# A change to a kernel

A Trainium2 kernel in raw Bass. Each change is traced through the code before it is run; then its result is given, and at the end why.

## The inputs

From the reference program:

~~~python
kernel_name = 'mk_adj_resnorm_d1_adj_128_269211'
_drawn_inputs = setup_inputs
def setup_inputs(seed: int = 0):
    np.random.seed(seed)
    _w = jnp.asarray
    def _rec_inputs():
        import jax
        import jax.numpy as jnp
        _gk = jax.random.key(seed)
        x = -9.806e-05 + 1 * jax.random.normal(jax.random.fold_in(_gk, 1), (8192, 128), jnp.float32)
        _a = jax.random.bernoulli(jax.random.fold_in(_gk, 2), 0.00390625, (8192, 8192))
        _a = jnp.logical_or(_a, jnp.eye(8192, dtype=bool))
        _af = _a.astype(jnp.float32)
        _af = _af * jax.random.uniform(jax.random.fold_in(_gk, 3), (8192, 8192), jnp.float32, 0.05, 1)
        adj = _af
        return x, adj
    x, adj = _rec_inputs()
    def _L0_gnn_setup():
        import jax, jax.numpy as jnp
        import numpy as np
        def _lap_mul(A, x):
            d = 1.0 / jnp.sqrt(jnp.sum(A, axis=-1))
            return d[:, None] * (A @ (d[:, None] * x))
        key = jax.random.key(seed)
        k1, k2, k3, k4, k5, k6 = jax.random.split(key, 6)
        N, D_IN, D_OUT = (4096, 128, 128)
        x = jax.random.normal(k1, (N, D_IN), dtype=jnp.float32)
        A = jax.random.uniform(k2, (N, N), dtype=jnp.float32)
        s1 = 1.0 / np.sqrt(D_IN)
        W1 = jax.random.uniform(k3, (D_IN, D_OUT), minval=-s1, maxval=s1, dtype=jnp.float32)
        b1 = jax.random.uniform(k4, (D_OUT,), minval=-s1, maxval=s1, dtype=jnp.float32)
        W2 = jax.random.uniform(k5, (D_IN, D_OUT), minval=-s1, maxval=s1, dtype=jnp.float32)
        b2 = jax.random.uniform(k6, (D_OUT,), minval=-s1, maxval=s1, dtype=jnp.float32)
        return {'x': x, 'A': A, 'W1': W1, 'b1': b1, 'W2': W2, 'b2': b2, 'sigma': 1, 'k': 4}
    _L0_gnn_all = _L0_gnn_setup()
    _L0_gnn_in = {k: v for k, v in _L0_gnn_all.items() if k in ('W1', 'b1', 'W2', 'b2', )}
    del _L0_gnn_all
    return {
        "x": x,
        "adj": adj,
        "L0_gnn_W1": _L0_gnn_in["W1"],
        "L0_gnn_b1": _L0_gnn_in["b1"],
        "L0_gnn_W2": _L0_gnn_in["W2"],
        "L0_gnn_b2": _L0_gnn_in["b2"],
    }
def setup_inputs(seed=0):
    import zlib
    import numpy as np
    out = dict(_drawn_inputs(seed))
    spreads = {}
    factors = {}
    for name, (base, spread) in spreads.items():
        noise = np.random.default_rng([zlib.crc32(name.encode()), seed]).standard_normal(out[name].shape)
        drawn = base * np.exp(spread * noise) if base else spread * noise
        out[name] = jnp.asarray(drawn.astype(out[name].dtype))
    for name, factor in factors.items():
        out[name] = (out[name] * factor).astype(out[name].dtype)
    return out
~~~

## The kernel

This version passes the check below. Parts that the changes do not touch are left out, as marked.

~~~python
import itertools
import numpy as np
import concourse.bass as bass
from concourse import mybir
from contextlib import ExitStack
F32 = mybir.dt.float32
F32R = mybir.dt.float32r
U32 = mybir.dt.uint32
ALU = mybir.AluOpType
ACT = mybir.ActivationFunctionType
AX = mybir.AxisListType.X
N, D, P = 8192, 128, 128
T = N // P
BC = 512
B = N // BC
TB = BC // P
KNN, TOP = 4, 8
GT = 8
G = T // GT
HB = 9
EC = 2 * BC
NE = N // EC
SQH = B // 2
SLOTS_A, SLOTS_B = 14, 4
SLOTS_2, SLOTS_X = 6, 2
SLOTS_END = (0, 1, 2, 3, SLOTS_2, SLOTS_2 + B // TB)
SLOTS_Y = {16: 2 * B // 4, 17: 3 * B // 4}
X_FROM = {14: 2 * B // 4, 15: 3 * B // 4}
STREAM_END = 12
ORDER_2 = (0, B - 1, B - 2) + tuple(range(1, B - 2))
YB = 7
SUMS_EARLY = 2
STEP_2 = 3
LOW_AT = 10
ROW_BANKS = (2, 0, 3)
DEFER = (0, 1, 2, 3, 4, 4, 4, 3, 1, 0, 0, 0, 0, 0, 0, 0)
AHEAD = 3
RAW_T = 6
BY_POOL = 2
RESTS = 2
LIGHTS, HEAVIES = range(HB), range(HB, B)
LAST = (G - 1) * GT // TB
FIN = (0, 1, 9, 2, 10, 3, 11, 4, 5, 12, 6, 7, 13, 8, 14, 15)
FIN_AT = (22, 28, 34, 41, 48, 55, 62, 69, 76, 83, 90, 97, 103, 109, 115, 123)
OPEN_T, SUM_AFTER, ACC_AT = 6, 4, (9, 20, 40)
SLOT = TB * BC
PT = 2
PIECE = PT * BC
PIECES = GT // PT
PRE = GT // 2
ROWS_X, XH = (10, 11, 12), PRE * 2 // TB
ROWS_0 = (*range(HB), *ROWS_X)
RAW, SPLIT, BANKS = 3, 2, 2
SEEDED = (3, 4, 5, 6, 7, 2)
PLAIN_TILES = 2
ON_POOL = tuple(k for k in range(HB * (GT // 2)) if k % 3 == 2 or 31 <= k)
LN_EPS, D2_EPS, SLOPE = 1e-5, 1e-10, 0.1
C_ID, C_WIN = 0, P
WIN = P + 2 * (SQH - 1)
C_E = C_WIN + WIN
C_MASK = C_E + SQH * P
C_ALL = C_MASK + 2
def constants():
    c = np.zeros((P, C_ALL), np.float32)
    c[:, C_ID:C_ID + P] = np.eye(P)
    c[:, C_WIN + 2 * (SQH - 1):C_WIN + 2 * SQH] = -0.5
    for k in range(SQH):
        c[2 * k:2 * k + 2, C_E + k * P:C_E + (k + 1) * P] = 1.0
    c[0::2, C_MASK] = 1.0
    c[1::2, C_MASK + 1] = 1.0
    return c
def held(b):
    return range(b - DEFER[b], b)
# ... lines 74 to 88 left out
        late = [] if b == 0 else [(b - 1, b - 1)] + [(r, b - 1) for r in reversed(held(b - 1))]
        products.append([(b, q) for q in on_arrival[:ahead]] + late + [(b, q) for q in on_arrival[ahead:]])
# ... lines 91 to 93 left out
def first_h(b):
    return LAST if b in LIGHTS else XH if b in ROWS_X else 0
# ... lines 96 to 107 left out
def build(nc, x, at, W1, b1, W2, b2, consts, out, xs_dram, xh_dram, xl_dram, acc_dram):
# ... lines 109 to 149 left out
    with ctx:
        top_of = {"next": -(-nc.sbuf_base // 64) * 64}
        def sb(name, shape, dt=F32, at=None):
            if at is None:
                at = top_of["next"]
                top_of["next"] += -(-int(np.prod(shape[1:])) * 4 // 64) * 64
            top_of[name] = at
            return nc.alloc_sbuf_tensor_at(name, shape, dt, offset=at)
        def sem(name):
            return ctx.enter_context(nc.semaphore(name))
# ... lines 160 to 201 left out
        ah = sb("ah", [P, SPLIT, PT, BC], F32R, at=over)
        al = sb("al", [P, SPLIT, PT, BC], F32R, at=over + SPLIT * PIECE * 4)
        xgh = sb("xgh", [P, GT, D], F32R, at=over + 2 * SPLIT * PIECE * 4)
# ... lines 205 to 209 left out
        def cut(n):
            at_[0] += n
            return R2[:, at_[0] - n:at_[0]]
        xg = cut(GT * D).rearrange("p (j d) -> p j d", j=GT)
        flush = cut(BC)
# ... lines 215 to 220 left out
        sidx = cut(T * KNN).bitcast(U32).rearrange("p (t m) -> p t m", t=T)
        assert at_[0] + GT * D <= N
        xgl = sb("xgl", [P, GT, D], F32R, at=top_of["R2"] + 4 * at_[0])
        acc_x2 = sb("acc_x2", [P, len(ROWS_X) - 1, BC], at=top_of["xgl"])
        acc_x = [R2[:, HB * BC:(HB + 1) * BC]] + [acc_x2[:, i] for i in range(len(ROWS_X) - 1)]
        xsh = sb("xsh", [P, T, D], F32R, at=top_of["zh"])
        xsl = sb("xsl", [P, T, D], F32R, at=top_of["zl"])
# ... lines 228 to 240 left out
        def low_tile(t):
            return xsl[:, t] if t < (G - 2) * GT else xsh[:, t + GT]
# ... lines 243 to 263 left out
        PS = ctx.enter_context(nc.psum_tensor("PS", [P, 8, BC], F32))
# ... lines 265 to 316 left out
        prodb = sem("prodb")
        flushed = sem("flushed")
        s_split = sem("s_split")
# ... lines 320 to 324 left out
        xgh_ok = sem("xgh_ok")
# ... lines 326 to 358 left out
        def hold(eng):
            eng.sem_inc(gate, 1)
        def bcast(ap, n):
            return ap.unsqueeze(len(ap.shape)).to_broadcast(list(ap.shape) + [n])
# ... lines 363 to 381 left out
        assert max(prod_at[r, q] for r, q in flat if q < 2 * TB) <= prod_at[B - 1, 2 * TB - 1]
# ... lines 383 to 389 left out
        CHAIN = 9
        def is_seeded(first, j, c):
            return c in SEEDED and not (first and j < PLAIN_TILES)
        def pair(first, j, c):
            k = c % 2 if first and j == 0 else c % 3
            return PS[:, (0, 2, 6)[k]:(0, 2, 6)[k] + 2]
        def count(g):
            return NP0 if is_first(g) else NP
        def pieces_before(g):
            return 0 if is_first(g) else NP * g + (NP0 - NP)
        def following(g, k):
            return (g, k + 1) if k + 1 < count(g) else (g + 1, 0)
# ... lines 402 to 413 left out
        def wait_rounded(eng, g, k):
            if on_pool(g, k):
                eng.wait_ge(rounded_pool, rounds_before(g) + rounds(g, k) + 1)
            else:
                eng.wait_ge(rounded, act_rounds_before(g) + k - rounds(g, k) + 1)
        def is_first(n):
            return isinstance(n, int) and n == 0
# ... lines 421 to 435 left out
                eng.wait_ge(yf_light, n_light[f])
            else:
                eng.wait_ge(yf_heavy, n_heavy[f])
        NP, NP0, LATE, LATE_IN, GAP = HB * PIECES, len(ROWS_0) * PIECES, 10, 18, 7
        EARLY_AT = (PRE + 2) * NE + GAP
        early, late = NP - LATE, LATE
        turn = [[[] for _ in range(NE)] for _ in range(GT)]
        for k in range(late):
            at_k = (2 * k + 1) * LATE_IN // (2 * late)
            turn[at_k // NE][at_k % NE].append((2, early + k))
        for k in range(early):
            at_k = 2 * NE + GAP + ((k + 1) * ((GT - 2) * NE - GAP) - 1) // early
            turn[at_k // NE][at_k % NE].append((1, k))
        turn_0 = [[[] for _ in range(NE)] for _ in range(GT)]
        turn_1 = [[[] for _ in range(NE)] for _ in range(GT)]
        turn_2 = [[[] for _ in range(NE)] for _ in range(GT)]
        for k in range(NP0):
            at_k = EARLY_AT + k * (2 * GT * NE + LATE_IN - EARLY_AT) // NP0
            assert k < NP0 // 2 or at_k >= (GT + 2) * NE + GAP
            table = (turn_0, turn_1, turn_2)[at_k // (GT * NE)]
            table[at_k // NE % GT][at_k % NE].append((at_k // (GT * NE), k))
        for j in range(GT):
            for c in range(NE):
                turn_2[j][c] += [bk for bk in turn[j][c] if bk[0] == 1]
        turn_last = [[[bk for bk in cell if bk[0] == 2] for cell in row] for row in turn]
        for k in range(NP):
            at_k = 2 * NE + GAP + ((k + 1) * ((GT - 2) * NE - GAP) - 1) // NP
            turn_last[at_k // NE][at_k % NE].append((1, k))
        def is_last(g):
            return isinstance(g, int) and g == G - 1
        def pieces_at(g, j, c):
            if isinstance(g, int) and (g < 3 or g == G - 1):
                return {0: turn_0, 1: turn_1, 2: turn_2, G - 1: turn_last}[g][j][c]
            return turn[j][c]
        def unit(g, k):
            if is_first(g):
                return k // (PIECES // 2)
            return k // PIECES
        def at_piece(g, k):
            if is_first(g):
                half_, k = k // (NP0 // 2), k % (NP0 // 2)
                return k // (PIECES // 2), half_ * (PIECES // 2) + k % (PIECES // 2)
            return k // PIECES, k % PIECES
        def opens(g, k):
            return k % (PIECES // 2 if is_first(g) else PIECES) == 0
        def closes(g, k):
            return opens(g, k + 1)
        def units_before(g):
            return 0 if is_first(g) else HB * g + (2 * len(ROWS_0) - HB)
        def last_unit(g):
            return 2 * len(ROWS_0) - 1 if is_first(g) else HB - 1
        def pieces_through(g, u):
            if is_first(g):
                return PIECES // 2 * (u + 1)
            return pieces_before(g) + PIECES * (u + 1)
        def chain_of(g, early_part):
            return 1 if early_part else g + 2
        def part_of(g, early_part):
            if early_part:
                return 0, PRE
            return (PRE, GT) if is_first(g) else (0, GT)
        def tiles_of(g, early_part):
            lo, hi = part_of(g, early_part)
            if is_first(g):
                return slice(lo, hi)
            return bass.ds(g * GT, GT)
        def has_next(g, back, k):
            return not (isinstance(g, int) and g == G - 1 and back == 1 and k == NP - 1)
        @block.sync
        def _(sp):
# ... lines 506 to 513 left out
            for n, (b, q) in enumerate(one + two):
# ... lines 515 to 520 left out
                elif m is not None:
                    sp.wait_ge(rows_added, (B - 1) * (m // B) + max(m % B, 1))
                    if one[m] in prod_at:
                        sp.wait_ge(prod1, prod_at[one[m]])
# ... lines 525 to 531 left out
            sp.wait_ge(prod2, len(two))
            sp.wait_ge(y_ok, B)
            sp.dma_start(xg, x[:, 0:GT]).then_inc(s_xn, 16)
            def group_loads(g, first):
                for k in range(count(g)):
                    ib, p = at_piece(g, k)
                    if first:
                        ib = ROWS_0[ib]
                    if not first or k >= RAW:
                        sp.wait_ge(rest, pieces_before(g) + (k - RAW + 1))
                    half = p % (TB // PT) * PT
                    src = at[ib, bass.ds(g * (GT // TB) + p // (TB // PT), 1), :, half:half + PT, :]
                    sp.dma_start(raw[k % RAW], src.rearrange("o p k c -> p (o k) c")).then_inc(ld_b[k % RAW], 16)
                    if k == RAW - 1 + (NP0 // 2 if first else 0):
                        sp.wait_ge(xg_ok, chain_of(g, False))
                        dst = xs_dram[bass.ds(g * GT * P, GT * P)]
                        sp.dma_start(dst.rearrange("(t p) d -> p t d", p=P), xg).then_inc(s_xg, 16)
                        dst = xh_dram[bass.ds(g, 1)].rearrange("o p t d -> p (o t) d")
                        sp.dma_start(dst, xgh[:, :, :].bitcast(F32)).then_inc(s_split, 16)
                        dst = xl_dram[bass.ds(g, 1)].rearrange("o p t d -> p (o t) d")
                        sp.dma_start(dst, xgl[:, :, :].bitcast(F32)).then_inc(s_split, 16)
                        sp.wait_ge(s_xg, 16 * (g + 1))
                        sp.dma_start(xg, x[:, bass.ds((g + 1) * GT, GT)]).then_inc(s_xn, 16)
            group_loads(0, True)
            with sp.Fori(1, G - 1) as g:
                group_loads(g, False)
            def load_t(u):
                b, h = tail[u]
                if u >= RAW_T and plain[u - RAW_T]:
                    sp.wait_ge(prod_t, u - RAW_T + 1)
                elif u >= RAW_T:
                    wait_rest(sp, u - RAW_T)
                sp.dma_start(raw_t[u % RAW_T], at[b, h]).then_inc(ld_t[u % RAW_T], 16)
            def load_xs(g):
                low = g if g < G - 2 else G - 1
                sp.dma_start(xsh[:, g * GT:(g + 1) * GT].bitcast(F32), xh_dram[g]).then_inc(s_xs[g], 16)
                dst = (xsl if g < G - 2 else xsh)[:, low * GT:(low + 1) * GT].bitcast(F32)
                sp.dma_start(dst, xl_dram[g]).then_inc(s_xs[g], 16)
            sp.wait_ge(s_split, 32 * (G - 1))
            sp.wait_ge(placed, T - 1)
            for g in range(2):
# ... lines 573 to 579 left out
            load_t(4)
            sp.wait_ge(prodb, pieces_before(G - 1))
            load_t(5)
            for u in range(RAW_T, len(tail)):
# ... lines 584 to 599 left out
        def _(pe):
# ... lines 601 to 681 left out
            def scores(g, j, c, first):
                par = j % 2
                if c == 0:
                    pe.wait_ge(st_ok, 2 * (GT * g + j) + 2)
                if first and j == 0:
                    pe.wait_ge(z2_ok, min(B, 2 * c + 4))
                    pe.wait_ge(zl_ok, min(B, 2 * c + 4))
                on_seed = is_seeded(first, j, c)
                if first and j == PLAIN_TILES and c == 0:
                    pe.wait_ge(sq_row_ok, len(SEEDED))
                if on_seed:
                    pe.wait_ge(seeded, len(SEEDED) * (GT * g + j - PLAIN_TILES) + c - SEEDED[-1] + 1)
                elif not (first and j == 0):
                    pe.wait_ge(copied, NE * (GT * g + j) + (c - 2 if c >= 3 else (-1, 0, -2)[c]))
                elif c >= 2:
                    pe.wait_ge(copied, c - 1)
                for h in range(2):
                    cc = 2 * c + h
                    bank = pair(first, j, c)[:, h]
                    cols = slice(cc * BC, (cc + 1) * BC)
                    pe.matmul(bank, zst[:, par, 0], zh[:, cols], start=not on_seed, stop=False, skip_group_check=True)
                    pe.matmul(bank, zst[:, par, 0], zl[:, cols], start=False, stop=False, skip_group_check=True)
                    i = pe.matmul(bank, zst[:, par, 1], zh[:, cols], start=False, stop=on_seed, skip_group_check=True)
                if not on_seed:
                    if first and j == 0 and c % (NE // 2) == 0:
                        pe.wait_ge(sqn_ok, 1 + c // (NE // 2))
                    for h in range(2):
                        cc = 2 * c + h
                        i = pe.matmul(pair(first, j, c)[:, h], sel[:, cc % SQH], sqn[:, cc // SQH], start=False,
                                      stop=True, skip_group_check=True)
                i.then_inc(gram, 1)
            def squares_row(i):
                c = SEEDED[i]
                before = [k for k in range(i) if SEEDED[k] % 3 == c % 3]
                if before:
                    pe.wait_ge(sq_row_ok, before[-1] + 1)
                else:
                    pe.wait_ge(copied, PLAIN_TILES * NE)
                for h in range(2):
                    cc = 2 * c + h
                    m = pe.matmul(pair(False, 0, c)[:, h], sel[:, cc % SQH], sqn[:, cc // SQH], start=True, stop=True)
                m.then_inc(sq_rows, 1)
            def piece(g, k):
                if k:
                    second_half(g, k - 1)
                (ib, p), u, s = at_piece(g, k), unit(g, k), k % SPLIT
                bank = PS[:, 4 + u % BANKS]
                if opens(g, k):
                    if not (is_first(g) and u < BANKS):
                        pe.wait_ge(flushed, units_before(g) + max(u - BANKS + 1, 0))
                    if k == 0:
                        pe.wait_ge(xg_ok, chain_of(g, is_first(g)))
                    if is_first(g) and k == NP0 // 2:
                        pe.wait_ge(xg_ok, chain_of(g, False))
                wait_rounded(pe, g, k)
                for kk in range(PT):
                    t = p * PT + kk
                    pe.matmul(bank, xgh[:, t], ah[:, s, kk], start=opens(g, k) and kk == 0, stop=False)
                    i = pe.matmul(bank, xgl[:, t], ah[:, s, kk], start=False, stop=False)
                i.then_inc(ah_read, 1)
                if k == count(g) - 1:
                    second_half(g, k)
            def second_half(g, k):
                (ib, p), u, s = at_piece(g, k), unit(g, k), k % SPLIT
                pe.wait_ge(rest, pieces_before(g) + k + 1)
                for kk in range(PT):
                    i = pe.matmul(PS[:, 4 + u % BANKS], xgh[:, p * PT + kk], al[:, s, kk], start=False,
                                  stop=closes(g, k) and kk == PT - 1)
                i.then_inc(prodb, 1)
            def group_pe(g):
                for j in range(GT):
                    for c in range(NE):
                        scores(g, j, c, is_first(g))
                        if is_first(g) and (j, c) == (0, 0):
                            z_raw(B - 1)
                            z_transposed(B - 2)
                            squares(B - 3)
                        if is_first(g) and (j, c) == (0, 1):
                            z_transposed(B - 1)
                            squares(B - 2)
                        if is_first(g) and (j, c) == (0, 2):
                            squares(B - 1)
                        if is_first(g) and (j, c) == (PLAIN_TILES - 1, NE - 1):
                            for i in range(len(SEEDED)):
                                squares_row(i)
                        for back, k in pieces_at(g, j, c):
                            piece(g - back, k)
            pe.wait_ge(y_saved, B)
            for g in (0, 1, 2):
                group_pe(g)
            with pe.Fori(3, G - 1) as g:
                group_pe(g)
            group_pe(G - 1)
            pe.wait_ge(copied, NE * T)
            pe.wait_ge(flushed, units_before(G - 1))
            def quad(u):
                b, h = tail[u]
# ... lines 779 to 786 left out
                elif first and not light and b >= HB + 2:
                    pe.wait_ge(yf_heavy, b - HB - 1)
                if plain[u]:
                    pe.wait_ge(xg_ok, chain_of(G - 1, False))
# ... lines 791 to 838 left out
        def _(act):
# ... lines 840 to 900 left out
            def s_of_distances(g, early_part=False):
                lo, hi = part_of(g, early_part)
                act.wait_ge(dist_ok, chain_of(g, early_part))
                act.activation(dist[:, lo:hi], dist[:, lo:hi], ACT.Sqrt).then_inc(act3, 1)
                act.wait_ge(act3, chain_of(g, early_part))
                act.activation(near[:, lo:hi], dist[:, lo:hi], ACT.Exp, scale=-0.5).then_inc(near_ok, 1)
            def root_of_sums(g, early_part=False):
                lo, hi = part_of(g, early_part)
                act.wait_ge(r2_ok, chain_of(g, early_part))
                act.activation(tiny[:, 1, lo:hi], tiny[:, 0, lo:hi], ACT.Sqrt).then_inc(root2_ok, 1)
            def round_piece(g, k):
                n = pieces_before(g) + k
                act.wait_ge(ld_b[k % RAW], raw_turn(g, k))
                if not (isinstance(g, int) and n < SPLIT):
                    act.wait_ge(ah_read, n - SPLIT + 1)
                    act.wait_ge(rest, n - SPLIT + 1)
                act.activation(ah[:, k % SPLIT], raw[k % RAW], ACT.Copy).then_inc(rounded, 1)
            def flush_unit(g, u):
                act.wait_ge(prodb, pieces_through(g, u))
                if not (is_first(g) and u == 0):
                    act.wait_ge(s_acc, 16 * (units_before(g) + u))
                act.activation(flush, PS[:, 4 + u % BANKS], ACT.Copy).then_inc(flushed, 1)
            def copy_squares(i):
                act.wait_ge(y_ok, B)
                act.wait_ge(sq_rows, i + 1)
                act.activation(sq_row[SEEDED[i]], pair(False, 0, SEEDED[i]), ACT.Copy).then_inc(sq_row_ok, 1)
            def seed(c):
                act.activation(pair(False, 0, c), sq_row[c], ACT.Copy).then_inc(seeded, 1)
            def group_act(g):
                first = isinstance(g, int) and g == 0
                for j in range(GT):
                    for c in range(NE):
                        if c == 0 and not (first and j < 2):
                            act.wait_ge(placed, GT * g + j - 1)
                        if c == 0 and first and j == 0:
                            act.wait_ge(prod2, len(two))
                            act.wait_ge(xl_ok, len(halves))
                        if c == 0 and first and j == 1:
                            act.wait_ge(sqs, B)
                        act.wait_ge(gram, NE * (GT * g + j) + c + 1)
                        act.activation(score[j % 2][:, c * EC:(c + 1) * EC].rearrange("p (b c) -> p b c", b=2),
                                       pair(first, j, c), ACT.Copy).then_inc(copied, 1)
                        if first and (j, c) == (PLAIN_TILES - 1, NE - 1):
                            for i in range(len(SEEDED)):
                                copy_squares(i)
                            act.wait_ge(sq_row_ok, len(SEEDED))
                            seed(SEEDED[-1])
                        if first and (j, c) == (0, 0):
                            z_split(B - 2)
                            z_squares(B - 1)
                        if first and (j, c) == (0, 1):
                            z_split(B - 1)
                        if not first and (j, c) == (1, 3):
                            s_of_distances(g - 1)
                        if not first and (j, c) == (1, 6):
                            root_of_sums(g - 1)
                        if first and (j, c) == (PRE + 1, 3):
                            s_of_distances(g, True)
                        if first and (j, c) == (PRE + 1, 6):
                            root_of_sums(g, True)
                        if first and (j, c) == (PRE + 2, 3):
                            round_piece(0, 0)
                        for back, k in pieces_at(g, j, c):
                            if has_next(g, back, k) and not on_pool(*following(g - back, k)):
                                round_piece(*following(g - back, k))
                        if c + 3 in SEEDED and not (first and j < PLAIN_TILES):
                            act.wait_ge(copied, NE * (GT * g + j) + c + 1)
                            seed(c + 3)
                        last = is_last(g) and j == GT - 1
                        if c == SEEDED[-1] + 3 and not (first and j < PLAIN_TILES) and not last:
                            act.wait_ge(copied, NE * (GT * g + j) + c + 1)
                            seed(SEEDED[-1])
                        if (j, c) == (2, 3) and not (isinstance(g, int) and g < 2):
                            flush_unit(g - 2, last_unit(g - 2))
                        for back, k in pieces_at(g, j, c):
                            if k and opens(g - back, k):
                                flush_unit(g - back, unit(g - back, k) - 1)
            group_act(0)
            for g in (1, 2):
                group_act(g)
            with act.Fori(3, G - 1) as g:
                group_act(g)
            group_act(G - 1)
            flush_unit(G - 2, HB - 1)
            act.wait_ge(prodb, pieces_before(G - 1))
            def round_t(u):
                act.wait_ge(ld_t[u % RAW_T], 16 * (u // RAW_T + 1))
                wait_halves_free(act, u)
                act.activation(ah_t[place_of[u] % 2][:, :, :], raw_t[u % RAW_T], ACT.Copy).then_inc(rnd_t, 1)
            def load_xb(f):
                if f >= 2:
# ... lines 992 to 999 left out
            def heavy_y(f):
                act.wait_ge(u_ok, f + 1)
                if f >= 2:
                    act.wait_ge(v_ok, f - 1)
                act.activation(yf[f % 2], PS[:, (FIN[f] - HB) % 2], ACT.Copy).then_inc(yf_heavy, 1)
            def root_var(f):
                act.wait_ge(var_ok, f + 1)
# ... lines 1007 to 1053 left out
        def _(pool):
            def stationary(g, j, first):
                if not (first and j < 2):
                    pool.wait_ge(gram, NE * (GT * g + j - 1))
                    hold(pool)
                t = (GT * g + j) * P
                pool.tensor_copy(zst[:, j % 2, 0], zh[:, bass.ds(t, P)]).then_inc(st_ok, 1)
                pool.tensor_copy(zst[:, j % 2, 1], zl[:, bass.ds(t, P)]).then_inc(st_ok, 1)
            def add_unit(g, u):
                pool.wait_ge(flushed, units_before(g) + u + 1)
                hold(pool)
                if is_first(g) and u < len(ROWS_0):
                    pool.dma_start(acc_dram[u], flush).then_inc(s_acc, 16)
                else:
                    pool.dma_start(acc_dram[u % len(ROWS_0)], flush, accum_op=ALU.add).then_inc(s_acc, 16)
            def rest_of_piece(g, k):
                n = pieces_before(g) + k
                if on_pool(g, k):
                    pool.wait_ge(ld_b[k % RAW], raw_turn(g, k))
                    hold(pool)
                    if not (isinstance(g, int) and n < SPLIT):
                        pool.wait_ge(ah_read, n - SPLIT + 1)
                        hold(pool)
                        pool.wait_ge(rest, n - SPLIT + 1)
                        hold(pool)
                    pool.tensor_copy(ah[:, k % SPLIT], raw[k % RAW]).then_inc(rounded_pool, 1)
                if not (isinstance(g, int) and n < SPLIT):
                    pool.wait_ge(prodb, n - SPLIT + 1)
                    hold(pool)
                wait_rounded(pool, g, k)
                pool.tensor_tensor(al[:, k % SPLIT], raw[k % RAW], ah[:, k % SPLIT].bitcast(F32), ALU.subtract)\
                    .then_inc(rest, 1)
            def take_first(g):
                if not is_first(g):
                    pool.wait_ge(near_ok, chain_of(g - 1, False))
                    hold(pool)
                pool.wait_ge(placed, GT * g + 1)
                hold(pool)
                pool.tensor_scalar(dist[:, 0:1], top[:, 0:1, 0:KNN], -2.0, None, ALU.mult)
                pool.tensor_copy(sidx[:, bass.ds(g * GT, 1)], place[:, 0:1, 0:KNN]).then_inc(taken, 1)
            def take_others(g, early_part=False):
                lo, hi = part_of(g, early_part)
                start = max(lo, 1)
                tiles = slice(lo, hi) if is_first(g) else bass.ds(g * GT, GT)
                others = slice(start, hi) if is_first(g) else bass.ds(g * GT + 1, GT - 1)
                lk = Link(pool, pool3, CHAIN * (chain_of(g, early_part) - 1))
                pool.wait_ge(taken, g + 1)
                hold(pool)
                pool.wait_ge(placed, GT * g + hi)
                hold(pool)
                lk(pool.tensor_scalar(dist[:, start:hi], top[:, start:hi, 0:KNN], -2.0, None, ALU.mult))
                hold(pool)
                lk(pool.tensor_tensor(dist[:, lo:hi], dist[:, lo:hi], bcast(sq[:, tiles], KNN), ALU.add))
                hold(pool)
                pool.tensor_scalar(dist[:, lo:hi], dist[:, lo:hi], 0.0, D2_EPS, ALU.max, ALU.add).then_inc(dist_ok, 1)
                i = pool.tensor_copy(sidx[:, others], place[:, start:hi, 0:KNN])
                if not early_part:
                    i.then_inc(idx_ok, 1)
            def near_sums(g, early_part=False):
# ... lines 1113 to 1120 left out
                hold(pool)
                pool.tensor_tensor(tiny[:, 0, lo:hi], tiny[:, 2, lo:hi], rowsum[:, tiles], ALU.add).then_inc(r2_ok, 1)
                pool.tensor_copy(sval[:, tiles], near[:, lo:hi])
                pool.wait_ge(r2_ok, chain_of(g, early_part))
                hold(pool)
            def scale_of_rows(g, early_part=False):
                lo, hi = part_of(g, early_part)
                lk = Link(pool, pool3, CHAIN * (chain_of(g, early_part) - 1) + 4)
                pool.wait_ge(recip_ok, chain_of(g, early_part))
                hold(pool)
                refine(lk, pool, tiny[:, 0, lo:hi], tiny[:, 3, lo:hi], tiny[:, 2, lo:hi], tiny[:, 4, lo:hi])
                hold(pool)
                lk(pool.tensor_copy(d2s[:, tiles_of(g, early_part)], tiny[:, 4, lo:hi]))
                assert 4 + lk.n == CHAIN
                pool.sem_inc(d2_ok, 1)
            def scale_xg(g, early_part=False):
                lo, hi = part_of(g, early_part)
                pool.wait_ge(s_xn, 16 * (g + 1))
                hold(pool)
                pool.wait_ge(d2_ok, chain_of(g, early_part))
                hold(pool)
                pool.tensor_tensor(xg[:, lo:hi], xg[:, lo:hi], bcast(tiny[:, 4, lo:hi], D), ALU.mult)\
                    .then_inc(xg_scaled, 1)
            def high_of_xg(g, early_part=False):
                lo, hi = part_of(g, early_part)
                if not is_first(g):
                    pool.wait_ge(prodb, pieces_before(g))
                    hold(pool)
                    pool.wait_ge(s_split, 32 * g)
                    hold(pool)
                pool.wait_ge(xg_scaled, chain_of(g, early_part))
                hold(pool)
                pool.tensor_copy(xgh[:, lo:hi, :], xg[:, lo:hi]).then_inc(xgh_ok, 1)
            def low_of_xg(g, early_part=False):
                lo, hi = part_of(g, early_part)
                pool.wait_ge(xgh_ok, chain_of(g, early_part))
                pool.tensor_tensor(xgl[:, lo:hi, :], xg[:, lo:hi], xgh[:, lo:hi, :].bitcast(F32), ALU.subtract)\
                    .then_inc(xg_ok, 1)
            def group_pool(g):
                first = isinstance(g, int) and g == 0
                for j in range(GT):
                    if j < GT - 1:
                        stationary(g, j + 1, first)
                    elif not (isinstance(g, int) and g == G - 1):
                        stationary(g + 1, 0, False)
                    for c in range(NE):
                        if not first and (j, c) == (1, 1):
                            take_others(g - 1)
                        if not first and (j, c) == (1, 4):
                            near_sums(g - 1)
                        if not first and (j, c) == (2, 0):
                            scale_of_rows(g - 1)
                        if (j, c) == (3, 0) and not is_last(g):
                            take_first(g)
                        if not first and (j, c) == (2, 0):
                            scale_xg(g - 1)
                        if not first and (j, c) == (2, 2):
                            high_of_xg(g - 1)
                        if not first and (j, c) == (2, 2):
                            low_of_xg(g - 1)
                        if first and (j, c) == (PRE + 1, 1):
                            take_others(g, True)
                        if first and (j, c) == (PRE + 1, 4):
                            near_sums(g, True)
                        if first and (j, c) == (PRE + 2, 0):
                            scale_of_rows(g, True)
                            scale_xg(g, True)
                        if first and (j, c) == (PRE + 2, 2):
                            high_of_xg(g, True)
                            low_of_xg(g, True)
                        if first and (j, c) == (PRE + 2, 3):
                            rest_of_piece(0, 0)
                        if (j, c) == (2, 3) and not (isinstance(g, int) and g < 2):
                            add_unit(g - 2, last_unit(g - 2))
                        for back, k in pieces_at(g, j, c):
                            if has_next(g, back, k):
                                rest_of_piece(*following(g - back, k))
                            if k and opens(g - back, k):
                                add_unit(g - back, unit(g - back, k) - 1)
            pool.wait_ge(z2_ok, 2 + GT // TB)
            pool.wait_ge(zl_ok, 2 + GT // TB)
            stationary(0, 0, True)
            group_pool(0)
            for g in (1, 2):
                group_pool(g)
            with pool.Fori(3, G - 1) as g:
                group_pool(g)
            group_pool(G - 1)
            add_unit(G - 2, HB - 1)
            for u in range(BY_POOL):
                pool.wait_ge(rnd_t, u + 1)
                pool.tensor_tensor(al_t[u % 2][:, :, :], raw_t[u % RAW_T], ah_t[u % 2][:, :, :].bitcast(F32),
                                   ALU.subtract).then_inc(al_pool, 1)
            pool.wait_ge(xg_ok, chain_of(G - 1, False))
            dst = xs_dram[(G - 1) * GT * P:G * GT * P]
            pool.dma_start(dst.rearrange("(t p) d -> p t d", p=P), xg).then_inc(s_xg_last, 16)
            pool.wait_ge(idx_ok, G)
            pool.wait_ge(s_xg, 16 * (G - 1))
# ... lines 1219 to 1478 left out
def kernel(x, adj, L0_gnn_W1, L0_gnn_b1, L0_gnn_W2, L0_gnn_b2):
# ... lines 1480 to 1486 left out
        "W2": np.ascontiguousarray(L0_gnn_W2), "b2": np.ascontiguousarray(L0_gnn_b2),
        "consts": constants(),
    }
    nc = bacc.Bacc("TRN2", target_bir_lowering=False, num_devices=1)
    ins = {k: nc.dram_tensor(k, a.shape, F32, kind="ExternalInput").ap() for k, a in arrays.items()}
    out = nc.dram_tensor("out", (P, T, D), F32, kind="ExternalOutput").ap()
    xs_dram = nc.dram_tensor("xs_dram", (N, D), F32, kind="Internal").ap()
    xh_dram, xl_dram = (nc.dram_tensor(n, (G, P, GT, D), F32, kind="Internal").ap() for n in ("xh_dram", "xl_dram"))
    acc_dram = nc.dram_tensor("acc_dram", (len(ROWS_0), P, BC), F32, kind="Internal").ap()
# ... lines 1496 to 1499 left out
~~~

## The check

Each version is built for the chip and then run in the instruction-level simulator with its race detector on. The run must end, and the outputs must be finite and agree with the reference within bounds. A version can fail by a data race, a semaphore race, a deadlock, NaN or inf, wrong values, a read of memory that it has not written, or a refusal by the build. The simulator fills memory that was never written with NaN and refuses most reads of bytes that still belong to an earlier tile.

## Change 1, to the kernel above

~~~diff
--- before.py
+++ after.py
@@ -53,7 +53,8 @@
 RAW, SPLIT, BANKS = 3, 2, 2
 SEEDED = (3, 4, 5, 6, 7, 2)
 PLAIN_TILES = 2
-ON_POOL = tuple(k for k in range(HB * (GT // 2)) if k % 3 == 2 or 31 <= k)
+ON_POOL = tuple(range(1, HB * (GT // 2) - 4, 2))
+START_AT = 3 * GT
 LN_EPS, D2_EPS, SLOPE = 1e-5, 1e-10, 0.1
 C_ID, C_WIN = 0, P
 WIN = P + 2 * (SQH - 1)
@@ -221,6 +222,8 @@
         sidx = cut(T * KNN).bitcast(U32).rearrange("p (t m) -> p t m", t=T)
         assert at_[0] + GT * D <= N
         xgl = sb("xgl", [P, GT, D], F32R, at=top_of["R2"] + 4 * at_[0])
+        xgh_of = (xgh, sb("xgh_odd", [P, GT, D], F32R))
+        xgl_of = (xgl, sb("xgl_odd", [P, GT, D], F32R))
         acc_x2 = sb("acc_x2", [P, len(ROWS_X) - 1, BC], at=top_of["xgl"])
         acc_x = [R2[:, HB * BC:(HB + 1) * BC]] + [acc_x2[:, i] for i in range(len(ROWS_X) - 1)]
         xsh = sb("xsh", [P, T, D], F32R, at=top_of["zh"])
@@ -436,31 +439,29 @@
                 eng.wait_ge(yf_light, n_light[f])
             else:
                 eng.wait_ge(yf_heavy, n_heavy[f])
-        NP, NP0, LATE, LATE_IN, GAP = HB * PIECES, len(ROWS_0) * PIECES, 10, 18, 7
-        EARLY_AT = (PRE + 2) * NE + GAP
-        early, late = NP - LATE, LATE
+        NP, NP0 = HB * PIECES, len(ROWS_0) * PIECES
+        SPAN = GT * NE
+        EARLY_AT = (PRE + 3) * NE - 1
         turn = [[[] for _ in range(NE)] for _ in range(GT)]
-        for k in range(late):
-            at_k = (2 * k + 1) * LATE_IN // (2 * late)
-            turn[at_k // NE][at_k % NE].append((2, early + k))
-        for k in range(early):
-            at_k = 2 * NE + GAP + ((k + 1) * ((GT - 2) * NE - GAP) - 1) // early
-            turn[at_k // NE][at_k % NE].append((1, k))
+        turn_last = [[[] for _ in range(NE)] for _ in range(GT)]
+        for k in range(NP):
+            back, at_k = divmod(START_AT + k * SPAN // NP, SPAN)
+            turn[at_k // NE][at_k % NE].append((1 + back, k))
+            if back:
+                turn_last[at_k // NE][at_k % NE].append((2, k))
+            at_k = START_AT + k * (SPAN - START_AT) // NP
+            turn_last[at_k // NE][at_k % NE].append((1, k))
         turn_0 = [[[] for _ in range(NE)] for _ in range(GT)]
         turn_1 = [[[] for _ in range(NE)] for _ in range(GT)]
         turn_2 = [[[] for _ in range(NE)] for _ in range(GT)]
         for k in range(NP0):
-            at_k = EARLY_AT + k * (2 * GT * NE + LATE_IN - EARLY_AT) // NP0
-            assert k < NP0 // 2 or at_k >= (GT + 2) * NE + GAP
-            table = (turn_0, turn_1, turn_2)[at_k // (GT * NE)]
-            table[at_k // NE % GT][at_k % NE].append((at_k // (GT * NE), k))
+            at_k = EARLY_AT + k * (2 * SPAN + START_AT - 1 - EARLY_AT) // NP0
+            assert k < NP0 // 2 or at_k >= SPAN + START_AT
+            table = (turn_0, turn_1, turn_2)[at_k // SPAN]
+            table[at_k // NE % GT][at_k % NE].append((at_k // SPAN, k))
         for j in range(GT):
             for c in range(NE):
                 turn_2[j][c] += [bk for bk in turn[j][c] if bk[0] == 1]
-        turn_last = [[[bk for bk in cell if bk[0] == 2] for cell in row] for row in turn]
-        for k in range(NP):
-            at_k = 2 * NE + GAP + ((k + 1) * ((GT - 2) * NE - GAP) - 1) // NP
-            turn_last[at_k // NE][at_k % NE].append((1, k))
         def is_last(g):
             return isinstance(g, int) and g == G - 1
         def pieces_at(g, j, c):
@@ -499,6 +500,10 @@
             if is_first(g):
                 return slice(lo, hi)
             return bass.ds(g * GT, GT)
+        def bank_of(g, odd, u):
+            return PS[:, 4 + (u if is_first(g) else u + 1 + odd) % BANKS]
+        def halves_of(odd):
+            return xgh_of[odd], xgl_of[odd]
         def has_next(g, back, k):
             return not (isinstance(g, int) and g == G - 1 and back == 1 and k == NP - 1)
         @block.sync
@@ -532,7 +537,8 @@
             sp.wait_ge(prod2, len(two))
             sp.wait_ge(y_ok, B)
             sp.dma_start(xg, x[:, 0:GT]).then_inc(s_xn, 16)
-            def group_loads(g, first):
+            def group_loads(g, odd, first):
+                xgh_g, xgl_g = halves_of(odd)
                 for k in range(count(g)):
                     ib, p = at_piece(g, k)
                     if first:
@@ -547,14 +553,16 @@
                         dst = xs_dram[bass.ds(g * GT * P, GT * P)]
                         sp.dma_start(dst.rearrange("(t p) d -> p t d", p=P), xg).then_inc(s_xg, 16)
                         dst = xh_dram[bass.ds(g, 1)].rearrange("o p t d -> p (o t) d")
-                        sp.dma_start(dst, xgh[:, :, :].bitcast(F32)).then_inc(s_split, 16)
+                        sp.dma_start(dst, xgh_g[:, :, :].bitcast(F32)).then_inc(s_split, 16)
                         dst = xl_dram[bass.ds(g, 1)].rearrange("o p t d -> p (o t) d")
-                        sp.dma_start(dst, xgl[:, :, :].bitcast(F32)).then_inc(s_split, 16)
+                        sp.dma_start(dst, xgl_g[:, :, :].bitcast(F32)).then_inc(s_split, 16)
+                    if k == RAW + (NP0 // 2 if first else 0):
                         sp.wait_ge(s_xg, 16 * (g + 1))
                         sp.dma_start(xg, x[:, bass.ds((g + 1) * GT, GT)]).then_inc(s_xn, 16)
-            group_loads(0, True)
-            with sp.Fori(1, G - 1) as g:
-                group_loads(g, False)
+            group_loads(0, 0, True)
+            with sp.Fori(1, G - 2, 2) as g:
+                group_loads(g, 1, False)
+                group_loads(g + 1, 0, False)
             def load_t(u):
                 b, h = tail[u]
                 if u >= RAW_T and plain[u - RAW_T]:
@@ -721,14 +729,17 @@
                     cc = 2 * c + h
                     m = pe.matmul(pair(False, 0, c)[:, h], sel[:, cc % SQH], sqn[:, cc // SQH], start=True, stop=True)
                 m.then_inc(sq_rows, 1)
-            def piece(g, k):
+            def piece(g, odd, k):
+                xgh_g, xgl_g = halves_of(odd)
                 if k:
-                    second_half(g, k - 1)
+                    second_half(g, odd, k - 1)
+                elif not is_first(g):
+                    second_half(g - 1, 1 - odd, count(g - 1) - 1)
                 (ib, p), u, s = at_piece(g, k), unit(g, k), k % SPLIT
-                bank = PS[:, 4 + u % BANKS]
+                bank = bank_of(g, odd, u)
                 if opens(g, k):
                     if not (is_first(g) and u < BANKS):
-                        pe.wait_ge(flushed, units_before(g) + max(u - BANKS + 1, 0))
+                        pe.wait_ge(flushed, units_before(g) + u - BANKS + 1)
                     if k == 0:
                         pe.wait_ge(xg_ok, chain_of(g, is_first(g)))
                     if is_first(g) and k == NP0 // 2:
@@ -736,19 +747,20 @@
                 wait_rounded(pe, g, k)
                 for kk in range(PT):
                     t = p * PT + kk
-                    pe.matmul(bank, xgh[:, t], ah[:, s, kk], start=opens(g, k) and kk == 0, stop=False)
-                    i = pe.matmul(bank, xgl[:, t], ah[:, s, kk], start=False, stop=False)
+                    pe.matmul(bank, xgh_g[:, t], ah[:, s, kk], start=opens(g, k) and kk == 0, stop=False)
+                    i = pe.matmul(bank, xgl_g[:, t], ah[:, s, kk], start=False, stop=False)
                 i.then_inc(ah_read, 1)
-                if k == count(g) - 1:
-                    second_half(g, k)
-            def second_half(g, k):
+                if k == NP - 1 and isinstance(g, int) and g == G - 2:
+                    second_half(g, odd, k)
+            def second_half(g, odd, k):
+                xgh_g = halves_of(odd)[0]
                 (ib, p), u, s = at_piece(g, k), unit(g, k), k % SPLIT
                 pe.wait_ge(rest, pieces_before(g) + k + 1)
                 for kk in range(PT):
-                    i = pe.matmul(PS[:, 4 + u % BANKS], xgh[:, p * PT + kk], al[:, s, kk], start=False,
+                    i = pe.matmul(bank_of(g, odd, u), xgh_g[:, p * PT + kk], al[:, s, kk], start=False,
                                   stop=closes(g, k) and kk == PT - 1)
                 i.then_inc(prodb, 1)
-            def group_pe(g):
+            def group_pe(g, odd):
                 for j in range(GT):
                     for c in range(NE):
                         scores(g, j, c, is_first(g))
@@ -765,13 +777,14 @@
                             for i in range(len(SEEDED)):
                                 squares_row(i)
                         for back, k in pieces_at(g, j, c):
-                            piece(g - back, k)
+                            piece(g - back, (odd + back) % 2, k)
             pe.wait_ge(y_saved, B)
             for g in (0, 1, 2):
-                group_pe(g)
-            with pe.Fori(3, G - 1) as g:
-                group_pe(g)
-            group_pe(G - 1)
+                group_pe(g, g % 2)
+            with pe.Fori(3, G - 2, 2) as g:
+                group_pe(g, 1)
+                group_pe(g + 1, 0)
+            group_pe(G - 1, 1)
             pe.wait_ge(copied, NE * T)
             pe.wait_ge(flushed, units_before(G - 1))
             def quad(u):
@@ -915,18 +928,18 @@
                     act.wait_ge(ah_read, n - SPLIT + 1)
                     act.wait_ge(rest, n - SPLIT + 1)
                 act.activation(ah[:, k % SPLIT], raw[k % RAW], ACT.Copy).then_inc(rounded, 1)
-            def flush_unit(g, u):
+            def flush_unit(g, odd, u):
                 act.wait_ge(prodb, pieces_through(g, u))
                 if not (is_first(g) and u == 0):
                     act.wait_ge(s_acc, 16 * (units_before(g) + u))
-                act.activation(flush, PS[:, 4 + u % BANKS], ACT.Copy).then_inc(flushed, 1)
+                act.activation(flush, bank_of(g, odd, u), ACT.Copy).then_inc(flushed, 1)
             def copy_squares(i):
                 act.wait_ge(y_ok, B)
                 act.wait_ge(sq_rows, i + 1)
                 act.activation(sq_row[SEEDED[i]], pair(False, 0, SEEDED[i]), ACT.Copy).then_inc(sq_row_ok, 1)
             def seed(c):
                 act.activation(pair(False, 0, c), sq_row[c], ACT.Copy).then_inc(seeded, 1)
-            def group_act(g):
+            def group_act(g, odd):
                 first = isinstance(g, int) and g == 0
                 for j in range(GT):
                     for c in range(NE):
@@ -970,18 +983,18 @@
                         if c == SEEDED[-1] + 3 and not (first and j < PLAIN_TILES) and not last:
                             act.wait_ge(copied, NE * (GT * g + j) + c + 1)
                             seed(SEEDED[-1])
-                        if (j, c) == (2, 3) and not (isinstance(g, int) and g < 2):
-                            flush_unit(g - 2, last_unit(g - 2))
                         for back, k in pieces_at(g, j, c):
                             if k and opens(g - back, k):
-                                flush_unit(g - back, unit(g - back, k) - 1)
-            group_act(0)
-            for g in (1, 2):
-                group_act(g)
-            with act.Fori(3, G - 1) as g:
-                group_act(g)
-            group_act(G - 1)
-            flush_unit(G - 2, HB - 1)
+                                flush_unit(g - back, (odd + back) % 2, unit(g - back, k) - 1)
+                            if k == 0 and not is_first(g - back):
+                                flush_unit(g - back - 1, (odd + back + 1) % 2, last_unit(g - back - 1))
+            for g in (0, 1, 2):
+                group_act(g, g % 2)
+            with act.Fori(3, G - 2, 2) as g:
+                group_act(g, 1)
+                group_act(g + 1, 0)
+            group_act(G - 1, 1)
+            flush_unit(G - 2, 0, HB - 1)
             act.wait_ge(prodb, pieces_before(G - 1))
             def round_t(u):
                 act.wait_ge(ld_t[u % RAW_T], 16 * (u // RAW_T + 1))
@@ -1141,22 +1154,24 @@
                 hold(pool)
                 pool.tensor_tensor(xg[:, lo:hi], xg[:, lo:hi], bcast(tiny[:, 4, lo:hi], D), ALU.mult)\
                     .then_inc(xg_scaled, 1)
-            def high_of_xg(g, early_part=False):
+            def high_of_xg(g, odd, early_part=False):
                 lo, hi = part_of(g, early_part)
-                if not is_first(g):
-                    pool.wait_ge(prodb, pieces_before(g))
+                xgh_g = halves_of(odd)[0]
+                if not (isinstance(g, int) and g < 2):
+                    pool.wait_ge(prodb, pieces_before(g - 1))
                     hold(pool)
-                    pool.wait_ge(s_split, 32 * g)
+                    pool.wait_ge(s_split, 32 * (g - 1))
                     hold(pool)
                 pool.wait_ge(xg_scaled, chain_of(g, early_part))
                 hold(pool)
-                pool.tensor_copy(xgh[:, lo:hi, :], xg[:, lo:hi]).then_inc(xgh_ok, 1)
-            def low_of_xg(g, early_part=False):
+                pool.tensor_copy(xgh_g[:, lo:hi, :], xg[:, lo:hi]).then_inc(xgh_ok, 1)
+            def low_of_xg(g, odd, early_part=False):
                 lo, hi = part_of(g, early_part)
+                xgh_g, xgl_g = halves_of(odd)
                 pool.wait_ge(xgh_ok, chain_of(g, early_part))
-                pool.tensor_tensor(xgl[:, lo:hi, :], xg[:, lo:hi], xgh[:, lo:hi, :].bitcast(F32), ALU.subtract)\
+                pool.tensor_tensor(xgl_g[:, lo:hi, :], xg[:, lo:hi], xgh_g[:, lo:hi, :].bitcast(F32), ALU.subtract)\
                     .then_inc(xg_ok, 1)
-            def group_pool(g):
+            def group_pool(g, odd):
                 first = isinstance(g, int) and g == 0
                 for j in range(GT):
                     if j < GT - 1:
@@ -1172,12 +1187,12 @@
                             scale_of_rows(g - 1)
                         if (j, c) == (3, 0) and not is_last(g):
                             take_first(g)
-                        if not first and (j, c) == (2, 0):
+                        if not first and (j, c) == (2, 2):
                             scale_xg(g - 1)
-                        if not first and (j, c) == (2, 2):
-                            high_of_xg(g - 1)
-                        if not first and (j, c) == (2, 2):
-                            low_of_xg(g - 1)
+                        if not first and (j, c) == (2, 4):
+                            high_of_xg(g - 1, 1 - odd)
+                        if not first and (j, c) == (2, 5):
+                            low_of_xg(g - 1, 1 - odd)
                         if first and (j, c) == (PRE + 1, 1):
                             take_others(g, True)
                         if first and (j, c) == (PRE + 1, 4):
@@ -1186,26 +1201,26 @@
                             scale_of_rows(g, True)
                             scale_xg(g, True)
                         if first and (j, c) == (PRE + 2, 2):
-                            high_of_xg(g, True)
-                            low_of_xg(g, True)
+                            high_of_xg(g, odd, True)
+                            low_of_xg(g, odd, True)
                         if first and (j, c) == (PRE + 2, 3):
                             rest_of_piece(0, 0)
-                        if (j, c) == (2, 3) and not (isinstance(g, int) and g < 2):
-                            add_unit(g - 2, last_unit(g - 2))
                         for back, k in pieces_at(g, j, c):
                             if has_next(g, back, k):
                                 rest_of_piece(*following(g - back, k))
                             if k and opens(g - back, k):
                                 add_unit(g - back, unit(g - back, k) - 1)
+                            if k == 0 and not is_first(g - back):
+                                add_unit(g - back - 1, last_unit(g - back - 1))
             pool.wait_ge(z2_ok, 2 + GT // TB)
             pool.wait_ge(zl_ok, 2 + GT // TB)
             stationary(0, 0, True)
-            group_pool(0)
-            for g in (1, 2):
-                group_pool(g)
-            with pool.Fori(3, G - 1) as g:
-                group_pool(g)
-            group_pool(G - 1)
+            for g in (0, 1, 2):
+                group_pool(g, g % 2)
+            with pool.Fori(3, G - 2, 2) as g:
+                group_pool(g, 1)
+                group_pool(g + 1, 0)
+            group_pool(G - 1, 1)
             add_unit(G - 2, HB - 1)
             for u in range(BY_POOL):
                 pool.wait_ge(rnd_t, u + 1)
@@ -1487,7 +1502,7 @@
         "W2": np.ascontiguousarray(L0_gnn_W2), "b2": np.ascontiguousarray(L0_gnn_b2),
         "consts": constants(),
     }
-    nc = bacc.Bacc("TRN2", target_bir_lowering=False, num_devices=1)
+    nc = bacc.Bacc("TRN2", target_bir_lowering=False, num_devices=1, dynamic_dma_scratch_size=8192)
     ins = {k: nc.dram_tensor(k, a.shape, F32, kind="ExternalInput").ap() for k, a in arrays.items()}
     out = nc.dram_tensor("out", (P, T, D), F32, kind="ExternalOutput").ap()
     xs_dram = nc.dram_tensor("xs_dram", (N, D), F32, kind="Internal").ap()
~~~

### Trace

1. The hunks in order.
- `ON_POOL` becomes the odd numbers 1 to 31, and `START_AT = 24` is added.
- `xgh_odd` and `xgl_odd` are new SBUF tensors, [128, 8, 128] each.
- The tables `turn`, `turn_0`, `turn_1`, `turn_2` and `turn_last` are rebuilt.
- `bank_of` and `halves_of` select PSUM banks 4/5 and the split buffers by group parity.
- SP stores `xgh_g`, `xgl_g`, and loads the next `xg` one piece later. Its loop has step 2.
- PE defers a group's last `second_half` to the next group's piece 0.
- ACT and Pool move the last flush and add of a group to that same cell.
- Pool moves `scale_xg`, `high_of_xg` and `low_of_xg`, and loosens the waits on `prodb` and `s_split` by one group.
- `dynamic_dma_scratch_size=8192` is passed to the builder.

2. Tables. GT = NE = 8, so SPAN = 64; NP = 36 and NP0 = 48. In `turn`, k = 0 falls at 24, k = 22 at 24 + 39 = 63, k = 23 at 64 (back 2, cell 0), and k = 35 at 86 (cell 22). Group 0 uses 55 + 2k: k = 0..4 in `turn_0`, 5..36 in `turn_1`, 37..47 in `turn_2` (last cell 21). For k = 24 the value is 103, at least 88, so the assertion holds. In `turn_last` the back 1 pieces run from 24 to 62. Every piece appears once and in order.

3. Loops and parity. `Fori(3, 6, 2)` gives 3 and 5, hence groups 3, 4, 5, 6; SP's `Fori(1, 6, 2)` gives groups 1 to 6. The parities passed are g % 2 throughout, and `(odd + back) % 2` gives the parity of `g - back`. Closed by the loop bounds.

4. Do the PSUM banks alternate across groups? Group 0 has 24 units, the last in bank 5. Group 1 (odd = 1) starts with (0 + 2) % 2, bank 4, and its unit 8 ends in bank 4. Group 2 starts with (0 + 1) % 2, bank 5, and ends in bank 5. Group 3 starts in bank 4. PE waits `flushed >= units_before(g) + u - BANKS + 1`, which for u = 0 means the unit two back, the former holder of that bank. ACT then reads the other bank. No collision follows.

5. Does the deferred `second_half` deadlock? For (g, 0), PE first needs `rest >= pieces_before(g)`. For g >= 2 Pool issues the rest of the last piece at the cell of piece 34 and the rest of (g, 0) at cell 22 (for g = 1 at the cell of piece 46 and at cell 21), both before the cell of (g, 0). At that cell Pool's rest of (g, 1) needs `prodb >= pieces_before(g)`, which the deferred half supplies. ACT's `flush_unit(g - 1, last)` needs the same value. `add_unit` follows. For group 6 the explicit `g == G - 2` test issues the half, because in `group_pe(G - 1)` the index 7 - 1 is an int. The tail flush uses odd = 0 for group 6. This order moves forward.

6. Slots `ah` and `al`. 48 and 36 are even, so k % 2 alternates across groups. The rounder waits `ah_read` and `rest` for n - 1, whichever engine rounds; the rest waits `prodb`. The bodies of `on_pool` and the round counters are left out, so their counting for `ON_POOL` is not judged.

7. SP. At k = 2 (26 in group 0) it waits `xg_ok`. Pool reaches `low_of_xg` at cell 21 of the next group, before it needs loads beyond the third: piece 0 is at cell 24, and for group 0 piece 27's rest is issued at cell 107 - 64 = 43. The next `xg` load at k = 3 still waits `s_xg >= 16 * (g + 1)`, and `scale_xg` waits `s_xn`. Moving it is safe.

8. Space and first writes. Each new tensor has 8 * 128 * 4 = 4096 bytes per partition, 8192 in all, and the scratch falls from the 16 KiB carveout to 8192, so growth equals what is released. The full total cannot be formed. `high_of_xg` writes `xgh_odd` and `low_of_xg` writes `xgl_odd` for group 1 before `xg_ok` admits PE. Whether the smaller ring holds the Pool descriptors of the unseen DMAs cannot be computed here.

9. Reuse of `xgh` by group g against group g - 2. PE readers: `pool.wait_ge(prodb, pieces_before(g - 1))` covers all pieces through g - 2, in order on PE. That half closes.

10. The DMA readers of the same buffer: `pool.wait_ge(s_split, 32 * (g - 1))`. Does 32 * (g - 1) mean that groups 0 to g - 2 have been stored? Take g = 2, run in group 3: the wait is `s_split >= 32`. Group 0's two stores give 32. Group 1's two stores also increment `s_split`. SP issues them after `xg_ok >= 3`, which Pool reaches at cell 21 of group 2, long before cell 20 of group 3. Both sets can therefore be counted when Pool waits for 32.

11. Is group 1's store ordered after group 0's completion? In the old code yes: `high_of_xg(1)` waited `s_split >= 32` before `xg_ok` could reach 3. Now `if not (isinstance(g, int) and g < 2)` skips that wait for g = 1. SP waits `s_xg`, which only the store of `xg` to `xs_dram` increments; the `xh` and `xl` stores do not touch it. The `ld_b` completions are other DMAs. No printed line waits for group 0's `s_split` before group 1's stores are issued.

12. Does the shared SP queue supply the order? The Trainium skill's page on DMA says completion is not FIFO per issuing engine, and that with two DMAs in flight on one semaphore a count can be filled by the later one's early engine completions. So, if nothing else orders the two groups' stores, 32 can be met by part of group 0's increments plus part of group 1's. Pool could then overwrite `xgh` while group 0's store still reads it. The same would hold for g = 3 (64, with 96 possible) up to g = 6.

13. Old form for comparison: the wait was 32 * g with exactly 32 * g issued, so no other increments could meet it. The per-slot semaphores `ld_b[k % RAW]` and the per-group `s_xs[g]` keep that property; `s_split` no longer has only the awaited increments issued.

14. Other moved places. `low_of_xg` at (2, 5) still waits `xgh_ok`; `scale_xg` at (2, 2) follows `scale_of_rows` at (2, 0). SP's closing `s_split >= 32 * (G - 1)` counts everything issued. The scaling of the last group's `xg` lies in left-out lines.

15. Weighing. The schedule, the banks and the deferred halves hold. The likely fault is the `s_split` wait, which increments from two groups' stores may meet, first possible at group 3. In timing, the older store would normally be long finished, so values would probably be right; the race detector is what should object. A pass remains possible if the detector takes one queue's DMAs as ordered. The forecast is a semaphore race on `s_split`.

Verdict before the run: it fails with a semaphore race (chance of passing: 27 in 100).

### Result

The version passed the check. It also gave the right result on a Trainium2 chip.

## Why change 1 passed

A near version deadlocked:

~~~text
DeadlockException: Deadlock detected!
simulate(): machine quiescent with 40 timeline(s) still parked — deadlock:
  core 0 I-13339: parked on SemWait { wait: SyncWait { sync_type: semaphore, id: 188, ant_name: Some("prodb"), wait_mode: sem_ge_imm, wait_value: Some(48), wait_reg: None }, receive_overhead_ns: 4 }
  core 0 I-16032: parked on SemWait { wait: SyncWait { sync_type: semaphore, id: 189, ant_name: Some("flushed"), wait_mode: sem_ge_imm, wait_value: Some(24), wait_reg: None }, receive_overhead_ns: 8 }
[cut]
~~~

From that version to this one (the hunks that bear on the fault; 4 others are left out):

~~~diff
--- before.py
+++ after.py
@@ -501,4 +501,6 @@
                 return slice(lo, hi)
             return bass.ds(g * GT, GT)
+        def bank_of(g, odd, u):
+            return PS[:, 4 + (u if is_first(g) else u + 1 + odd) % BANKS]
         def halves_of(odd):
             return xgh_of[odd], xgl_of[odd]
@@ -732,9 +734,11 @@
                 if k:
                     second_half(g, odd, k - 1)
+                elif not is_first(g):
+                    second_half(g - 1, 1 - odd, count(g - 1) - 1)
                 (ib, p), u, s = at_piece(g, k), unit(g, k), k % SPLIT
-                bank = PS[:, 4 + u % BANKS]
+                bank = bank_of(g, odd, u)
                 if opens(g, k):
                     if not (is_first(g) and u < BANKS):
-                        pe.wait_ge(flushed, units_before(g) + max(u - BANKS + 1, 0))
+                        pe.wait_ge(flushed, units_before(g) + u - BANKS + 1)
                     if k == 0:
                         pe.wait_ge(xg_ok, chain_of(g, is_first(g)))
@@ -980,16 +984,16 @@
                             act.wait_ge(copied, NE * (GT * g + j) + c + 1)
                             seed(SEEDED[-1])
-                        if (j, c) == (2, 3) and not (isinstance(g, int) and g < 2):
-                            flush_unit(g - 2, last_unit(g - 2))
                         for back, k in pieces_at(g, j, c):
                             if k and opens(g - back, k):
-                                flush_unit(g - back, unit(g - back, k) - 1)
-            group_act(0)
-            for g in (1, 2):
-                group_act(g)
-            with act.Fori(3, G - 1) as g:
-                group_act(g)
-            group_act(G - 1)
-            flush_unit(G - 2, HB - 1)
+                                flush_unit(g - back, (odd + back) % 2, unit(g - back, k) - 1)
+                            if k == 0 and not is_first(g - back):
+                                flush_unit(g - back - 1, (odd + back + 1) % 2, last_unit(g - back - 1))
+            for g in (0, 1, 2):
+                group_act(g, g % 2)
+            with act.Fori(3, G - 2, 2) as g:
+                group_act(g, 1)
+                group_act(g + 1, 0)
+            group_act(G - 1, 1)
+            flush_unit(G - 2, 0, HB - 1)
             act.wait_ge(prodb, pieces_before(G - 1))
             def round_t(u):
@@ -1202,6 +1206,4 @@
                         if first and (j, c) == (PRE + 2, 3):
                             rest_of_piece(0, 0)
-                        if (j, c) == (2, 3) and not (isinstance(g, int) and g < 2):
-                            add_unit(g - 2, last_unit(g - 2))
                         for back, k in pieces_at(g, j, c):
                             if has_next(g, back, k):
@@ -1209,4 +1211,6 @@
                             if k and opens(g - back, k):
                                 add_unit(g - back, unit(g - back, k) - 1)
+                            if k == 0 and not is_first(g - back):
+                                add_unit(g - back - 1, last_unit(g - back - 1))
             pool.wait_ge(z2_ok, 2 + GT // TB)
             pool.wait_ge(zl_ok, 2 + GT // TB)
~~~

The riskiest place is where a group's last unit leaves PSUM. By the new tables, group 0's piece 46 falls at 55 + 92 = 147, cell (2, 3) of group 2, and piece 47 at 149, cell (2, 5).

The near version kept the last flush and add at `(j, c) == (2, 3)`, ahead of the loop over pieces. There Pool's `add_unit` waits `flushed` 24 before that cell's `rest_of_piece` for piece 47. ACT's `flush_unit` waits `prodb` 48, and PE cannot give 48 before that rest. These values match the two parked waits. The message names no engines, so the pair is likely Pool and ACT. In the kernel before the change, the tables ended below `LATE_IN` = 18, before cell 19.

Now both calls hang on `if k == 0 and not is_first(g - back)`, cell 24. Pool has by then issued the rest of piece 47, PE makes the deferred `second_half` first in piece 0, and ACT can flush.

The new unit may start with the old one unflushed: the wait is `units_before(g) + u - BANKS + 1`, 23 for group 1. `bank_of` keeps the two in different banks even after a group of 9 units. The code decides: a wait must not stand ahead of the work that meets it.

The trace in hindsight. Steps 10 to 12, weighed in step 15, went wrong as a forecast. They took `pool.wait_ge(s_split, 32 * (g - 1))` to be a wait that the checker would refuse. The reading of the code was incomplete: no printed line waits for group 0's `s_split` before group 1's stores, but `sp` waits `rest >= 48` before the load ahead of them, and that `rest` follows the `ld_b` count of piece 47's load, issued from `sp` after group 0's `xh_dram` and `xl_dram` stores. The race detector reported nothing; likely it takes the two groups' stores as ordered by this, but no run shows why.

The printed schedule did show the slack: group 0's stores are issued in group 1, and Pool's reuse comes at cell (2, 4) of group 3. The right result on the chip fits that slack and does not prove the order. The original kernel waited `32 * g`; the passing version waits `32 * (g - 1)` with one more group's stores issued, and has the order of the stores from `rest` and `ld_b`.

Steps 4 and 5 closed the real risks, though step 5 did not run the old (2, 3) position against piece 47.

To carry over. When pieces of work are rescheduled, place each fixed flush or add against the cell of the last piece it waits for, on every engine, and recheck bank parity when a group has an odd number of units. A shared DMA semaphore with two groups outstanding is a weakness by the skill page when no chain of waits orders them, but not by itself a sign that this checker objects.
